# A change to a kernel

A Trainium2 kernel in raw Bass. Each change is traced through the code before it is run; then its result is given, and at the end why.

## The inputs

From the reference program:

~~~python
kernel_name = 'mk_decoder_postln_d1_seqx_r8_e80d7c'
~~~

The reference program's inputs, by name, type and shape:

~~~text
x: float32 [8, 256, 128]
ctx_1024: float32 [8, 256, 128]
L0_attn_ln_scale: float32 [128]
L0_attn_ln_bias: float32 [128]
L0_attn_qkv_kernel: float32 [128, 3, 1024]
L0_attn_out_kernel: float32 [1024, 128]
L0_xattn_Wq: float32 [128, 128]
L0_xattn_Wk: float32 [128, 128]
L0_xattn_Wv: float32 [128, 128]
L0_xattn_gru_wih: float32 [384, 128]
L0_xattn_gru_whh: float32 [384, 128]
L0_xattn_gru_bih: float32 [384]
L0_xattn_gru_bhh: float32 [384]
L0_xattn_slot_norm_w: float32 [128]
L0_xattn_input_norm_w: float32 [128]
L0_ffn_w_g: float32 [128, 8]
L0_ffn_c_fc: float32 [8, 128, 512]
L0_ffn_c_proj: float32 [8, 512, 128]
~~~

## The kernel

This version passes the check below. Parts that the changes do not touch are left out, as marked.

~~~python
from contextlib import ExitStack
import concourse.bass as bass
from concourse import mybir
F32 = mybir.dt.float32
BF16 = mybir.dt.bfloat16
I32 = mybir.dt.int32
U32 = mybir.dt.uint32
ALU = mybir.AluOpType
ACT = mybir.ActivationFunctionType
AX = mybir.AxisListType
P = 128
B8 = 8
S, B, D = 8, 256, 128
N = S * B
T = N // P
H, DH = 16, 64
HP = H // 2
# ... lines 18 to 20 left out
ITERS = 3
E, TOPK, F = 8, 2, 512
CAP = int(TOPK * 1.25 * N / E)
CAP += CAP % 2
CT = CAP // P
NT = E * CT
FC = F // P
NOWHERE = 1 << 20
OFF = -1.0e30
NEG_INF = -1.0e9
LN_EPS, RMS_EPS, SUM_EPS, OUT_EPS = 1e-6, 1e-6, 1e-6, 1e-5
def build(nc, x, ctx_in, ln_scale, ln_bias, qkv_w, out_w, Wq, Wk, Wv, wih, whh, bih, bhh,
          slot_w, input_w, w_g, c_fc, c_proj, out):
    with ExitStack() as ctx:
        def sb(name, shape, dt=F32):
            return ctx.enter_context(nc.sbuf_tensor(name, shape, dt))
        def sem(name):
            return ctx.enter_context(nc.semaphore(name))
        ps = ctx.enter_context(nc.psum_tensor("ps", [P, 8, 512], F32))
        xg = sb("xg", [P, T, D])
        ctx_t = sb("ctx_t", [P, T, D])
        wqkv = sb("wqkv", [P, 3 * H * DH])
        wo = sb("wo", [P, HP, D])
        x1T = sb("x1T", [P, N])
        x1n = sb("x1n", [P, T, D])
        h = wqkv[:, 0:N].rearrange("p (t d) -> p t d", t=T)
        kq = sb("kq", [P, N])
        vp = sb("vp", [P, T, D])
        ident = sb("ident", [P, P])
# ... lines 50 to 56 stand in the diff
        mv = sb("mv", [P, T, 2])
        var = sb("var", [P, T])
        rs = sb("rs", [P, T])
        rt = sb("rt", [P, T])
        xn = sb("xn", [P, GL, D])
        lnT = sb("lnT", [P, GL * P])
        pool_a = sb("pool_a", [P, HP * 512])
        pool_k = sb("pool_k", [P, HP * GL * 2 * P])
        pool_v = sb("pool_v", [P, GL * H * DH])
        pool_p = sb("pool_p", [P, 2 * H * P])
# ... lines 67 to 88 left out
        bias = sb("bias", [P, 4 * D], BF16)
        wg = sb("wg", [P, E])
# ... lines 91 to 113 left out
        sq_out = carve(pool_k, 8 * D)
        n_mx = sb("n_mx", [P, 2, 2])
# ... lines 116 to 132 stand in the diff
        slot_lo = sb("slot_lo", [P, TOPK * T], I32)
        hi_f = sb("hi_f", [P, TOPK * T])
        lo_f = sb("lo_f", [P, TOPK * T])
        wt = sb("wt", [P, TOPK * T])
# ... lines 137 to 148 stand in the diff
        i8 = sb("i8", [P, T, 8], U32)
        pick = sb("pick", [P, TOPK, T])
        hot = sb("hot", [P, E, TOPK * T], BF16)
        top = sb("top", [P, 3, T])
        top_m = sb("top_m", [P, T])
        expt = sb("expt", [P, 3, T])
# ... lines 155 to 161 stand in the diff
        x2_rows = nc.dram_tensor("x2_rows", [N, D], F32, kind="Internal").ap()
        results = nc.dram_tensor("results", [TOPK * N, D], F32, kind="Internal").ap()
        ld_x, ld_x_rest, ld_ctx, ld_w, ld_wo, ld_vec = (sem(n) for n in ("ld_x", "ld_x_rest", "ld_ctx", "ld_w", "ld_wo", "ld_vec"))
        pool_link = sem("pool_link")
        biases = sem("biases")
        consts = sem("consts")
        zeroed = sem("zeroed")
        dve_link = sem("dve_link")
        xn_ready = sem("xn_ready")
        b0_full, b0_free = sem("b0_full"), sem("b0_free")
        b1_full, b1_free_dve, b1_free_act = sem("b1_full"), sem("b1_free_dve"), sem("b1_free_act")
        o_full, o_free = sem("o_full"), sem("o_free")
        s_full0, s_full1, s_free0, s_free1 = sem("s_full0"), sem("s_full1"), sem("s_free0"), sem("s_free1")
        shifted, exped, probs, spread = sem("shifted"), sem("exped"), sem("probs"), sem("spread")
        pv0, pv1, ctx0, ctx1 = sem("pv0"), sem("pv1"), sem("ctx0"), sem("ctx1")
        ld_small, ld_bias, ld_in = sem("ld_small"), sem("ld_bias"), sem("ld_in")
        turned_w, w_done_dve, w_done_act = sem("turned_w"), sem("w_done_dve"), sem("w_done_act")
        c_scaled, c_rs = sem("c_scaled"), sem("c_rs")
        cT_full, cT_free, kq_full, kq_free, v_full, v_free = (sem(n) for n in ("cT_full", "cT_free", "kq_full", "kq_free", "v_full", "v_free"))
        x1_ready, x1T_full, x1T_free, h0_full, h0_free, x1n_ready = (sem(n) for n in (
            "x1_ready", "x1T_full", "x1T_free", "h0_full", "h0_free", "x1n_ready"))
        (sn_ready, t12_full, snh_ready, sB_full, negmax, exB, vr_ready, u_full, upd_ready, t3_full, updT_ready,
# ... lines 184 to 193 stand in the diff
        ld_xe, ld_we = [ld_xe0, ld_xe1], [ld_we0, ld_we1]
        xeT_full, xeT_free, fc_full, gelu_done, pr_full, eo_ready, returned0, returned1 = (sem(n) for n in (
# ... lines 196 to 202 stand in the diff
        B1_ITEMS = HP + GL
        def b0_item(sg, k):
# ... lines 205 to 207 left out
        def wait(eng, s, value):
            if not (isinstance(value, int) and value <= 0):
# ... lines 210 to 212 left out
        BLOCKS = ITERS * B8
        @block.sync
        def _(sp):
# ... lines 216 to 220 left out
            sp.dma_start(wqkv[:, :], qkv_w.rearrange("c t k -> c (t k)")).then_inc(ld_w, 16)
            load_tokens(GL, T, ld_x_rest)
            sp.dma_start(wo[:, :, :], out_w.rearrange("(h k) c -> k h c", k=P)).then_inc(ld_wo, 16)
            sp.dma_start(ctx_t[:, :, :], ctx_in.rearrange("s (t p) c -> p (s t) c", p=P)).then_inc(ld_ctx, 16)
            for k, w in enumerate((Wq, Wk, Wv)):
                sp.dma_start(w_nat[:, k, :], w).then_inc(ld_small, 16)
            sp.dma_start(w_nat[:, 3:6, :], wih.rearrange("(g p) c -> p g c", p=P)).then_inc(ld_small, 16)
            sp.dma_start(w_nat[:, 6:9, :], whh.rearrange("(g p) c -> p g c", p=P)).then_inc(ld_small, 16)
            for k in range(3):
                sp.dma_start(b_rows[k:k + 1, 0, :], bih.rearrange("(a n) -> a n", a=1)).then_inc(ld_bias, 16)
                sp.dma_start(b_rows[k:k + 1, 1, :], bhh.rearrange("(a n) -> a n", a=1)).then_inc(ld_bias, 16)
            sp.dma_start(wg[:, :], w_g).then_inc(ld_bias, 16)
            sp.wait_ge(zeroed, 4)
            for a in range(TOPK * N // (P * 8)):
                sp.dma_start(results[a * P * 8:(a + 1) * P * 8, :].rearrange("(p j) c -> p j c", j=8),
                             zeros[:, :].rearrange("p (j c) -> p j c", j=8)).then_inc(r_zeroed, 16)
            def load_weights(e, r, reuse):
                if reuse:
                    sp.wait_ge(pr_full, e - 1)
                sp.dma_start(cfc[:, r, :], c_fc[e]).then_inc(ld_we[r], 16)
                sp.dma_start(cpr[:, r, :, :], c_proj[e].rearrange("(f p) d -> p f d", p=P)).then_inc(ld_we[r], 16)
# ... lines 242 to 248 stand in the diff
                load_weights(e, e % 2, True)
            for r in range(2):
                sp.wait_ge(returned[r], 16 * NT // 2)
            for q in range(4):
                for k in range(TOPK):
                    sp.dma_start(part[k][:, 4 * q:4 * q + 4, :],
                                 results[k * N + q * 512:k * N + (q + 1) * 512, :].rearrange("(t p) c -> p t c", p=P)
# ... lines 256 to 262 stand in the diff
        def _(pool):
            pool.memset(ident[:, :], 0.0).then_inc(consts, 1)
            pool.memset(full_mask[:, :], 0.0).then_inc(consts, 1)
            pool.wait_ge(consts, 2)
            pool.affine_select(out=ident[:, :], in_=ident[:, :], compare_op=ALU.not_equal, fill=1.0,
                               base=0, pattern=[[-1, P]], channel_multiplier=1).then_inc(consts, 1)
            pool.affine_select(out=full_mask[:, :], in_=full_mask[:, :], compare_op=ALU.is_ge, fill=OFF,
                               base=0, pattern=[[-1, P]], channel_multiplier=1).then_inc(consts, 1)
            pool.wait_ge(consts, 4)
            cols = full_mask[:, :].rearrange("p (a s) -> p a s", s=S)
            pool.affine_select(out=cols, in_=cols, compare_op=ALU.is_ge, fill=OFF,
                               base=S - 1, pattern=[[S, P // S], [0, S]], channel_multiplier=-1).then_inc(consts, 1)
            pool.memset(kz[0:DH, :, :, 1, :], 0.0).then_inc(zeroed, 1)
# ... lines 276 to 290 stand in the diff
                pool.wait_ge(pool_link, count)
            pool.wait_ge(ld_bias, 112)
            pool.tensor_copy(b_sum[:, 0:D], b_rows[:, 0, 2 * D:3 * D]).then_inc(pool_link, 1)
# ... lines 294 to 300 stand in the diff
                link(4 * k + 3, pool.tensor_copy(b_cut[:, :], b_sum[:, :]))
                link(4 * k + 4, pool.tensor_scalar(b_one[:, :], b_cut[:, :], ident[0:3, k:k + 1], None, ALU.mult))
                link(4 * k + 5, pool.tensor_tensor(b_part[:, :], b_part[:, :], b_one[:, :], ALU.add))
            pool.tensor_copy(bias[0:3, :], b_part[:, :]).then_inc(biases, 1)
            pool.wait_ge(c_rs, 1)
            for g in range(4):
                rows4 = ctx_t[:, 4 * g:4 * g + 4, :]
                pool.tensor_tensor(rows4, rows4, c_r[:, 4 * g:4 * g + 4].unsqueeze(2).to_broadcast([P, 4, D]), ALU.mult
                                   ).then_inc(c_scaled, 1)
# ... lines 310 to 320 stand in the diff
                for j in range(CT):
                    c = e * CT + j
                    pool.indirect_dma_start(xe[:, r, j, :], None, x2_rows[:, :],
                                            bass.IndirectOffsetOnAxis(t_src[:, c:c + 1], 0),
                                            bounds_check=N - 1, oob_is_err=False).then_inc(ld_xe[r], 16)
            def send_back(e, r):
                pool.wait_ge(eo_ready, e + 1)
                for j in range(CT):
                    c = e * CT + j
                    pool.indirect_dma_start(results[:, :], bass.IndirectOffsetOnAxis(t_dst[:, c:c + 1], 0),
                                            eo[:, r, j, :], None, bounds_check=TOPK * N - 1, oob_is_err=False
                                            ).then_inc(returned[r], 16)
            pool.wait_ge(x2_stored, 32)
            pool.wait_ge(src_ready, 1)
            fetch(0, 0)
            fetch(1, 1)
            pool.wait_ge(r_zeroed, 16 * TOPK * N // (P * 8))
            pool.wait_ge(dst_ready, 1)
            for e in range(E):
# ... lines 340 to 345 stand in the diff
                pe.wait_ge(xn_ready, sg + 1)
                wait(pe, b0_free, b0_item(sg, 0))
# ... lines 348 to 369 left out
            def scores(sg, first, g):
# ... lines 371 to 375 left out
                for half in range(2):
                    if not (first and g == 0):
                        pe.wait_ge(s_free1 if half else s_free0, n)
# ... lines 379 to 383 left out
                    last.then_inc(s_full1 if half else s_full0, 1)
            def weigh(sg, g, first):
# ... lines 386 to 389 left out
                for half in range(2):
                    if not (first and g == 0):
                        pe.wait_ge(ctx1 if half else ctx0, n)
# ... lines 393 to 399 left out
                    last.then_inc(pv1 if half else pv0, 1)
# ... lines 401 to 459 left out
            pe.wait_ge(consts, 5)
# ... lines 461 to 533 left out
            def gates(n, b):
                pe.wait_ge(updT_ready, n + 1)
                wait(pe, npre_ready, n - 1)
                for t in range(2):
                    bank = ps[:, 4 + 2 * (b % 2) + t, :]
# ... lines 539 to 543 left out
            def step(n, k):
# ... lines 545 to 552 left out
                if 0 <= k < BLOCKS:
# ... lines 554 to 558 left out
            with pe.Fori(0, ITERS - 1) as it:
                for k in range(3, 11):
# ... lines 561 to 594 stand in the diff
                last.then_inc(xeT_full, 1)
            def expand_expert(pair, r, e):
                pe.wait_ge(ld_we[r], 32 * pair + 32)
                pe.wait_ge(xeT_free, e + 1)
                for f in range(FC):
# ... lines 600 to 603 left out
                    pe.matmul(ps[:, b0 + 1, 0:CAP - 512], w, xeT[:, r, 512:CAP], start=True, stop=True
                              ).then_inc(fc_full, 1)
# ... lines 606 to 611 stand in the diff
                        last = pe.matmul(ps[:, 6 + bank, col:col + P], hT[:, r, f, j * P:(j + 1) * P], cpr[:, r, f, :],
                                         start=(f == 0), stop=(f == FC - 1))
                last.then_inc(pr_full, 1)
            def experts(pair, final):
# ... lines 616 to 621 stand in the diff
            turn_expert(0, 0, 0)
            experts(0, False)
            with pe.Fori(1, E // 2 - 1) as pair:
                experts(pair, False)
            experts(E // 2 - 1, True)
        @block.vector
        def _(dve):
            links = [0]
            def link(ins, base=None):
                links[0] += 1
                ins.then_inc(dve_link, 1)
                dve.wait_ge(dve_link, links[0] if base is None else base + links[0])
            def rsqrt(base, a, y, t, guess=True, steps=3):
                if guess:
                    link(dve.tensor_scalar(t.bitcast(I32), a.bitcast(I32), 1, None, ALU.logical_shift_right), base)
                    link(dve.tensor_scalar(y.bitcast(I32), t.bitcast(I32), -1.0, float(0x5F3759DF), ALU.mult, ALU.add),
                         base)
                for _ in range(steps):
                    link(dve.tensor_tensor(t, y, y, ALU.mult), base)
                    link(dve.scalar_tensor_tensor(t, t, -0.5, a, ALU.mult, ALU.mult), base)
                    link(dve.scalar_tensor_tensor(y, t, 1.5, y, ALU.add, ALU.mult), base)
            def stats(g0, g1, src, eps):
                if src is not None:
# ... lines 645 to 650 stand in the diff
                link(dve.tensor_scalar(var[:, g0:g1], mv[:, g0:g1, 1], eps, None, ALU.add))
                rsqrt(None, var[:, g0:g1], rs[:, g0:g1], rt[:, g0:g1])
            def normalise_in(sg):
                wait(dve, b0_full, b0_item(sg - 1, 1))
                for g in range(GL):
                    n = GL * sg + g
                    last = dve.tensor_scalar(xn[:, g, :], xg[:, n, :], mv[:, n, 0:1],
                                             rs[:, n:n + 1] if isinstance(n, int) else rs[:, bass.ds(n, 1)],
# ... lines 659 to 679 left out
            def shift(n, g, base):
                link(dve.tensor_reduce(mx[:, :], sc[:, g % 2, :, :], AX.X, ALU.max), base)
                dve.tensor_tensor(sc[:, g % 2, :, :], sc[:, g % 2, :, :],
                                  mx[:, :].unsqueeze(2).to_broadcast([P, H, QB]), ALU.subtract).then_inc(shifted, 1)
# ... lines 684 to 697 left out
            def residual(n):
                dve.wait_ge(o_full, n + 1)
                row = xg[:, n, :]
                dve.tensor_tensor(row, row, ps[:, 7, 0:P], ALU.add).then_inc(o_free, 1)
# ... lines 702 to 715 left out
            def supergroup(sg, first, final, base):
# ... lines 717 to 771 left out
                if final:
                    dve.wait_ge(ld_in, 32)
                    dve.wait_ge(turned_w, 1)
                    dve.tensor_scalar(w_kq[:, :], ps[:, 0, 0:P], lnv[:, 3:4], None, ALU.mult).then_inc(w_done_dve, 1)
                    dve.tensor_scalar(w_v[:, :], ps[:, 0, P:2 * P], lnv[:, 3:4], None, ALU.mult).then_inc(w_done_dve, 1)
# ... lines 777 to 783 left out
            stats(0, GL, xg, LN_EPS)
            normalise_in(0)
            dve.wait_ge(consts, 5)
# ... lines 787 to 792 stand in the diff
            PER = 5 * GL
            with dve.Fori(1, SG - 1) as sg:
# ... lines 795 to 835 left out
            def scale_values(n, b, base):
# ... lines 837 to 839 left out
                dve.tensor_tensor(vr[:, b % 2, :, 0:D], vp[:, 2 * b:2 * b + 2, :],
                                  vr[:, b % 2, :, D:D + 1].to_broadcast([P, 2, D]), ALU.mult).then_inc(vr_ready, 1)
            def scale_updates(n, b, base):
# ... lines 843 to 847 left out
                dve.tensor_tensor(upd[:, b % 2, :, :], u[:, :, 0:D], r_sum[:, :].unsqueeze(2).to_broadcast([P, 2, D]),
                                  ALU.mult).then_inc(upd_ready, 1)
            def candidate(n, b, base):
# ... lines 851 to 853 left out
                dve.scalar_tensor_tensor(new[:, b % 2, :, :], tmp, 0.5, g[:, :, 0:D], ALU.mult, ALU.add
                                         ).then_inc(npre_ready, 1)
            def blend(n, b, base, final):
                dve.wait_ge(new_ready, n + 1)
                hb = h[:, 2 * b:2 * b + 2, :]
# ... lines 859 to 861 left out
                dve.scalar_tensor_tensor(hb, tmp2, 0.5, nb, ALU.mult, ALU.add).then_inc(h_ready, 1)
                if not final:
                    dve.wait_ge(h_ready, n + 1)
                    squares(2 * b, 0)
                    link(squares(2 * b + 1, 1), base)
            def step(n, k, base):
# ... lines 868 to 873 left out
                if 0 <= k - 1:
                    blend(n - 1, (k - 1) % 8, base, k - 1 >= BLOCKS - 8)
                    if (k - 1) % 4 == 3 and k - 1 < BLOCKS - 8:
                        b = (k - 1) % 8
                        slot_scale(2 * (b - 3), 2 * b + 2, base)
                if 0 <= k + 1 < BLOCKS:
                    scale_updates(n + 1, (k + 1) % 8, base)
                if 0 <= k + 2 < BLOCKS:
# ... lines 882 to 887 stand in the diff
                    last = squares(t, t // 2)
# ... lines 889 to 898 left out
            links[0] = done + PER_IT * (ITERS - 1)
# ... lines 900 to 978 stand in the diff
                dve.tensor_copy(xeT[:, r, :], src).then_inc(xeT_free, 1)
            def weigh_output(pair, e, r, reuse):
# ... lines 981 to 983 left out
                src = ps[:, 6:8, :].rearrange("p b n -> p (b n)")[:, 0:CAP].rearrange("p (j d) -> p j d", j=CT)
                w = t_wt[:, e * CT:(e + 1) * CT] if isinstance(e, int) else t_wt[:, bass.ds(e * CT, CT)]
                dve.tensor_tensor(eo[:, r, :, :], src, w.unsqueeze(2).to_broadcast([P, CT, D]), ALU.mult
                                  ).then_inc(eo_ready, 1)
            def experts(pair, reuse, final):
                for r in range(2):
                    e = 2 * pair + r
                    if not (final and r == 1):
# ... lines 992 to 1012 stand in the diff
                act.wait_ge(b0_full, b0_item(sg, 0) + 1)
                act.activation(lnT[:, :], ps[:, 0, :], ACT.Identity, bias=lnv[:, 1:2], scale=lnv[:, 0:1]
# ... lines 1015 to 1088 left out
            act.dma_start(lnv[:, 2:3], slot_w.rearrange("(p a) -> p a", a=1)).then_inc(ld_in, 16)
            act.dma_start(lnv[:, 3:4], input_w.rearrange("(p a) -> p a", a=1)).then_inc(ld_in, 16)
            act.dma_start(lnv[:, 0:1], ln_scale.rearrange("(p a) -> p a", a=1)).then_inc(ld_vec, 16)
            act.dma_start(lnv[:, 1:2], ln_bias.rearrange("(p a) -> p a", a=1)).then_inc(ld_vec, 16)
            act.wait_ge(ld_in, 32)
            act.activation(lnv[:, 4:5], lnv[:, 2:3], ACT.Copy, scale=float(D) ** -0.5).then_inc(w_done_act, 1)
# ... lines 1095 to 1133 left out
            def exponents(n, b):
# ... lines 1135 to 1137 left out
                for m in range(2):
                    last = act.activation(e_m[:, b % 2, m, :], ps[:, 1, m * 256:(m + 1) * 256], ACT.Exp,
                                          bias=n_mx[:, b % 2, m:m + 1], accum_out=den[:, b % 2, m:m + 1])
# ... lines 1141 to 1144 left out
            def half_tanh(n, b):
                act.wait_ge(g_full, n + 1)
                wait(act, h_ready, n - 1)
                act.activation(trz[:, b % 2, :, :], ps[:, 4 + 2 * (b % 2):6 + 2 * (b % 2), D:3 * D], ACT.Tanh, scale=0.5
                               ).then_inc(rz_ready, 1)
            def new_tanh(n, b):
                act.wait_ge(npre_ready, n + 1)
# ... lines 1152 to 1168 left out
            for k in range(8 * (ITERS - 1) + 3, BLOCKS + 1):
                step(k, k)
            for q in range(4):
                act.wait_ge(x2T_full, q + 1)
# ... lines 1173 to 1178 stand in the diff
                    wait(act, pr_full, e - 1)
                    b0 = 2 + 2 * (f % 2)
                    src = ps[:, b0:b0 + 2, :].rearrange("p b n -> p (b n)")[:, 0:CAP]
                    act.activation(hT[:, r, f, :], src, ACT.Gelu).then_inc(gelu_done, 1)
            def experts(pair):
                for r in range(2):
                    gelu(pair, r, 2 * pair + r)
# ... lines 1186 to 1191 stand in the diff
        'L0_ffn_c_proj']
def kernel(**inputs):
# ... lines 1194 to 1206 left out
~~~

## The check

Each version is built for the chip and then run in the instruction-level simulator with its race detector on. The run must end, and the outputs must be finite and agree with the reference within bounds. A version can fail by a data race, a semaphore race, a deadlock, NaN or inf, wrong values, a read of memory that it has not written, or a refusal by the build. The simulator fills memory that was never written with NaN and refuses most reads of bytes that still belong to an earlier tile. The race detector takes semaphore waits and drains, with what follows from them, as order. Queue order serves between TensorE's matmuls and transposes, except in the row-tile case below; on another engine it does not order a compute instruction's write after an earlier compute instruction's read, whatever the distance. It also counts as data races, when nothing orders them, two engines on one PSUM bank and 32-partition quadrant, reads included; two matmuls from different row tiles of one tiling mode into one bank and quadrant; and two Pool instructions in which different Q7 cores both read or both write the same 16 partitions, the cores being counted from each operand's start partition. A wait on an engine's compute instruction covers its earlier compute instructions. Most reads of SBUF or PSUM bytes last written under another tensor's name are refused, padding included.

## Change 1, to the kernel above

~~~diff
--- before.py
+++ after.py
@@ -50,7 +50,7 @@
         full_mask = sb("full_mask", [P, P])
         mask = sb("mask", [P, QB])
         ones_b = sb("ones_b", [P, P], BF16)
-        before = sb("before", [P, P], BF16)
+        not_before = sb("not_before", [P, P], BF16)
         zeros = sb("zeros", [P, 8 * D])
         lnv = sb("lnv", [P, 8])
         st = sb("st", [P, T, 6])
@@ -116,17 +116,19 @@
         den = sb("den", [P, 2, 2])
         r_sum = sb("r_sum", [P, 2])
         x2 = pool_v[:, 0:T * D].rearrange("p (t c) -> p t c", t=T)
-        hot_lo = pool_p[:, :].rearrange("p (q l) -> p q l", l=P)
-        hot_hi = pool_a[:, :].rearrange("p (q l) -> p q l", l=P)
+        QN = TOPK * T
+        hot_lo = pool_p[:, 0:QN * P // 2].bitcast(BF16).rearrange("p (q l) -> p q l", l=P)
+        rows_hi = pool_a[:, 0:QN * NT].bitcast(BF16).rearrange("p (q l) -> p q l", l=2 * NT)
+        wts_hi = pool_a[:, QN * NT:QN * NT * 5 // 2].bitcast(BF16).rearrange("p (q l) -> p q l", l=3 * NT)
         at[0] = 0
         xe = carve(pool_k, 2 * CAP).rearrange("p (r j c) -> p r j c", r=2, j=CT)
         xeT = carve(pool_k, 2 * CAP).rearrange("p (r n) -> p r n", r=2)
         hT = carve(pool_k, 2 * FC * CAP).rearrange("p (r f n) -> p r f n", r=2, f=FC)
         eo = pool_a[:, 0:2 * CAP].rearrange("p (r j d) -> p r j d", r=2, j=CT)
-        tile_hot = pool_v[:, T * D:T * D + TOPK * T * NT].rearrange("p (q l) -> p q l", l=NT)
+        tile_hot = pool_v[:, T * D:T * D + QN * NT // 2].bitcast(BF16).rearrange("p (q l) -> p q l", l=NT)
         part = [xg, ctx_t]
-        row_i = sb("row_i", [P, TOPK * T], I32)
-        row_f = sb("row_f", [P, TOPK * T])
+        row_i = sb("row_i", [P, TOPK * T + 1], I32)
+        row_f = sb("row_f", [P, TOPK * T + 1])
         iota_pi = sb("iota_pi", [P, P], I32)
         iota_p = sb("iota_p", [P, P])
         slot_hi = sb("slot_hi", [P, TOPK * T], I32)
@@ -137,12 +139,11 @@
         t_row = sb("t_row", [P, NT])
         t_wt = sb("t_wt", [P, NT])
         t_tmp = sb("t_tmp", [P, NT])
-        t_tmp2 = sb("t_tmp2", [P, NT])
+        w_cut = sb("w_cut", [P, 3, TOPK * T], BF16)
         t_dst = sb("t_dst", [P, NT], I32)
         t_src = sb("t_src", [P, NT], I32)
         iota_i = sb("iota_i", [P, E], I32)
         iota_e = sb("iota_e", [P, E])
-        e_base = sb("e_base", [P, E])
         seg = sb("seg", [P, E, TOPK * T])
         lg = sb("lg", [P, T, E])
         v8 = sb("v8", [P, T, 8])
@@ -155,7 +156,7 @@
         prob = sb("prob", [P, TOPK, T])
         tot = sb("tot", [P, E * TOPK * T])
         incl = sb("incl", [P, E * TOPK * T])
-        kept = sb("kept", [P, E * TOPK * T])
+        over = sb("over", [P, TOPK * T])
         slot = sb("slot", [P, TOPK * T])
         keep = sb("keep", [P, TOPK * T])
         slot_i = sb("slot_i", [P, TOPK * T], I32)
@@ -184,10 +185,12 @@
          g_full, rz_ready, npre_ready, new_ready, h_ready) = (sem(n) for n in (
              "sn_ready", "t12_full", "snh_ready", "sB_full", "negmax", "exB", "vr_ready", "u_full", "upd_ready",
              "t3_full", "updT_ready", "g_full", "rz_ready", "npre_ready", "new_ready", "h_ready"))
-        r_zeroed, x2_stored, padded, row_done, wt_done, table_full, dst_ready, src_ready = (sem(n) for n in (
-            "r_zeroed", "x2_stored", "padded", "row_done", "wt_done", "table_full", "dst_ready", "src_ready"))
-        lo_ready, hi_ready, idx_ready = sem("lo_ready"), sem("hi_ready"), sem("idx_ready")
-        x2_ready, x2T_full, x2T_free, lg_full = (sem(n) for n in ("x2_ready", "x2T_full", "x2T_free", "lg_full"))
+        r_zeroed, x2_stored, rows_a, rows_b, wts_ready, rows_full, wts_full, wts_kept, dst_ready, src_ready = (sem(n) for n in (
+            "r_zeroed", "x2_stored", "rows_a", "rows_b", "wts_ready", "rows_full", "wts_full", "wts_kept", "dst_ready", "src_ready"))
+        sum_ready, x2_scale, x2_low, x2_high, lg_kept = (sem(n) for n in ("sum_ready", "x2_scale", "x2_low", "x2_high", "lg_kept"))
+        halves_added, y_sums = sem("halves_added"), sem("y_sums")
+        lo_ready, hi_ready = sem("lo_ready"), sem("hi_ready")
+        x2T_full, x2T_free, lg_full = (sem(n) for n in ("x2T_full", "x2T_free", "lg_full"))
         hot_ready, rank_full, top_ready, expt_ready = (sem(n) for n in (
             "hot_ready", "rank_full", "top_ready", "expt_ready"))
         ld_xe0, ld_xe1, ld_we0, ld_we1 = (sem(n) for n in ("ld_xe0", "ld_xe1", "ld_we0", "ld_we1"))
@@ -196,7 +199,7 @@
             "xeT_full", "xeT_free", "fc_full", "gelu_done", "pr_full", "eo_ready", "returned0", "returned1"))
         returned = [returned0, returned1]
         ld_part = [sem(f"ld_part{q}") for q in range(4)]
-        y_ready = sem("y_ready")
+        y_ready, y_act = sem("y_ready"), sem("y_act")
         stored = sem("stored")
         block = ctx.enter_context(nc.Block())
         B0_ITEMS = 1 + HP + GL
@@ -242,7 +245,7 @@
             load_weights(0, 0, False)
             load_weights(1, 1, False)
             for half in range(2):
-                sp.wait_ge(x2_ready, 2 * half + 2)
+                sp.wait_ge(x2_high if half else x2_low, 2)
                 sp.dma_start(x2_rows[half * N // 2:(half + 1) * N // 2, :].rearrange("(t p) c -> p t c", p=P),
                              x2[:, half * T // 2:(half + 1) * T // 2, :]).then_inc(x2_stored, 16)
             for e in range(2, E):
@@ -256,7 +259,7 @@
                                  ).then_inc(ld_part[q], 16)
             out_t = out.rearrange("s (t p) c -> p (s t) c", p=P)
             for q in range(4):
-                sp.wait_ge(y_ready, q + 1)
+                sp.wait_ge(y_act if q < 2 else y_ready, q % 2 + 1)
                 sp.dma_start(out_t[:, 4 * q:4 * q + 4, :], h[:, 4 * q:4 * q + 4, :]).then_inc(stored, 16)
             sp.wait_ge(stored, 64)
         @block.gpsimd
@@ -276,15 +279,16 @@
             pool.memset(pool_p[:, :], 0.0).then_inc(zeroed, 1)
             pool.memset(zeros[:, :], 0.0).then_inc(zeroed, 1)
             pool.memset(ones_b[:, :], 1.0).then_inc(consts, 1)
-            pool.memset(before[:, :], 1.0).then_inc(consts, 1)
+            pool.memset(not_before[:, :], 0.0).then_inc(consts, 1)
             pool.memset(bias[:, :], 0.0).then_inc(consts, 1)
             pool.memset(seg[:, :, :], 1.0).then_inc(consts, 1)
             pool.wait_ge(consts, 9)
-            pool.affine_select(out=before[:, :], in_=before[:, :], compare_op=ALU.is_gt, fill=0.0,
+            pool.affine_select(out=not_before[:, :], in_=not_before[:, :], compare_op=ALU.is_gt, fill=-1.0,
                                base=0, pattern=[[1, P]], channel_multiplier=-1).then_inc(consts, 1)
             pool.memset(seg[:, :, 0:1], 0.0).then_inc(consts, 1)
             pool.iota(iota_i[:, :], pattern=[[1, E]], base=0, channel_multiplier=0).then_inc(consts, 1)
-            pool.iota(row_i[:, :], pattern=[[P, TOPK * T]], base=1, channel_multiplier=1).then_inc(consts, 1)
+            pool.iota(row_i[:, 0:TOPK * T], pattern=[[P, TOPK * T]], base=0, channel_multiplier=0).then_inc(consts, 1)
+            pool.iota(row_i[:, TOPK * T:TOPK * T + 1], pattern=[[1, 1]], base=1, channel_multiplier=1).then_inc(consts, 1)
             pool.iota(iota_pi[:, :], pattern=[[1, P]], base=0, channel_multiplier=0).then_inc(consts, 1)
             def link(count, ins):
                 ins.then_inc(pool_link, 1)
@@ -294,7 +298,7 @@
             pool.tensor_tensor(b_sum[:, D:3 * D], b_rows[:, 0, 0:2 * D], b_rows[:, 1, 0:2 * D], ALU.add).then_inc(pool_link, 1)
             link(3, pool.tensor_copy(b_sum[:, 3 * D:4 * D], b_rows[:, 1, 2 * D:3 * D]))
             link(4, pool.tensor_copy(b_cut[:, :], b_sum[:, :]))
-            pool.wait_ge(consts, 14)
+            pool.wait_ge(consts, 15)
             link(5, pool.tensor_scalar(b_part[:, :], b_cut[:, :], ident[0:3, 0:1], None, ALU.mult))
             for k in (1, 2):
                 link(4 * k + 2, pool.tensor_tensor(b_sum[:, :], b_sum[:, :], b_cut[:, :], ALU.subtract))
@@ -310,11 +314,24 @@
             for j in range(4):
                 pool.wait_ge(h0_free, j + 1)
                 pool.tensor_copy(quarter(x1n, j), quarter(h, j)).then_inc(x1n_ready, 1)
-            pool.wait_ge(h_ready, BLOCKS)
-            pool.memset(hot_hi[:, :, 2 * NT:P], 0.0).then_inc(padded, 1)
+            def second_sum(b):
+                pool.wait_ge(h_ready, BLOCKS - B8 + b + 1)
+                hb = h[:, 2 * b:2 * b + 2, :]
+                pool.tensor_tensor(hb, hb, x1n[:, 2 * b:2 * b + 2, :], ALU.add).then_inc(sum_ready, 1)
+            for b in range(5):
+                second_sum(b)
+            pool.wait_ge(x2_scale, 1)
+            for t in range(T // 2):
+                last = pool.tensor_scalar(x2[:, t, :], h[:, t, :], mv[:, t, 0:1], rs[:, t:t + 1], ALU.subtract, ALU.mult)
+                if t % 4 == 3:
+                    last.then_inc(x2_low, 1)
+                if t == 1:
+                    second_sum(5)
+                if t == 5:
+                    second_sum(6)
             pool.wait_ge(hi_ready, 1)
-            pool.tensor_tensor(hot_hi[:, :, 0:NT], tile_hot, row_f[:, :].unsqueeze(2).to_broadcast([P, TOPK * T, NT]),
-                               ALU.mult).then_inc(row_done, 1)
+            pool.tensor_tensor(rows_hi[:, :, 0:NT], tile_hot, row_f[:, 0:QN].unsqueeze(2).to_broadcast([P, QN, NT]),
+                               ALU.mult).then_inc(rows_a, 1)
             def fetch(e, r):
                 if e >= 2:
                     pool.wait_ge(xeT_full, e - 1)
@@ -340,6 +357,10 @@
                 if e + 2 < E:
                     fetch(e + 2, e % 2)
                 send_back(e, e % 2)
+            for q in range(4):
+                pool.wait_ge(ld_part[q], 32)
+                pool.tensor_tensor(xg[:, 4 * q:4 * q + 4, :], xg[:, 4 * q:4 * q + 4, :], ctx_t[:, 4 * q:4 * q + 4, :], ALU.add
+                                   ).then_inc(halves_added, 1)
         @block.tensor
         def _(pe):
             def turn_tokens(sg):
@@ -561,34 +582,47 @@
                     step(8 * it + k, k)
             for k in range(8 * (ITERS - 1) + 3, BLOCKS):
                 step(k, k)
-            for q in range(4):
-                pe.wait_ge(x2_ready, q + 1)
+            def turn_x2(q):
+                pe.wait_ge(x2_high if q >= 2 else x2_low, q % 2 + 1)
                 for k in range(4):
                     last = pe.transpose(ps[:, q, k * P:(k + 1) * P], x2[:, 4 * q + k, :], ident[:, :])
                 last.then_inc(x2T_full, 1)
-            for q in range(4):
-                pe.wait_ge(x2T_free, q + 1)
-                for k in range(4):
-                    t = 4 * q + k
-                    last = pe.matmul(ps[:, 4, t * E:(t + 1) * E], x1T[:, t * P:(t + 1) * P], wg[:, :],
+            def logits(t0, t1, bank):
+                pe.wait_ge(x2T_free, t1 // 4)
+                for t in range(t0, t1):
+                    last = pe.matmul(ps[:, bank, t * E:(t + 1) * E], x1T[:, t * P:(t + 1) * P], wg[:, :],
                                      start=True, stop=True)
-            last.then_inc(lg_full, 1)
+                last.then_inc(lg_full, 1)
+            for q in range(3):
+                turn_x2(q)
+            pe.wait_ge(npre_ready, BLOCKS - 1)
+            logits(0, 12, 4)
+            turn_x2(3)
+            logits(12, T, 5)
+            pe.wait_ge(npre_ready, BLOCKS)
             pe.wait_ge(hot_ready, 1)
             hot_flat = hot[:, :, :].rearrange("p e q -> p (e q)")
-            pe.matmul(ps[:, 5, 0:256], before[:, :], hot_flat, start=True, stop=True)
-            pe.matmul(ps[:, 6, 0:256], ones_b[:, :], hot_flat, start=True, stop=True).then_inc(rank_full, 1)
-            pe.wait_ge(padded, 1)
-            pe.wait_ge(row_done, 1)
-            pe.wait_ge(wt_done, 1)
+            pe.matmul(ps[:, 6, 0:256], ones_b[:, :], hot_flat, start=True, stop=True)
+            pe.matmul(ps[:, 7, 0:256], not_before[:, :], hot_flat, start=True, stop=True).then_inc(rank_full, 1)
+            pe.wait_ge(rows_a, 1)
+            pe.wait_ge(rows_b, 1)
             for k in range(TOPK):
                 pe.wait_ge(lo_ready, k + 1)
                 for q in range(k * T, (k + 1) * T):
-                    last = pe.matmul(ps[:, 7, 0:P], hot_lo[:, q, :], hot_hi[:, q, :], start=(q == 0),
-                                     stop=(q == TOPK * T - 1))
-            last.then_inc(table_full, 1)
+                    last = pe.matmul(ps[:, 4, 0:2 * NT], hot_lo[:, q, :], rows_hi[:, q, :], start=(q == 0),
+                                     stop=(q == QN - 1))
+            last.then_inc(rows_full, 1)
+            def weights_table():
+                pe.wait_ge(wts_ready, 1)
+                for q in range(QN):
+                    last = pe.matmul(ps[:, 6, 0:3 * NT], hot_lo[:, q, :], wts_hi[:, q, :], start=(q == 0),
+                                     stop=(q == QN - 1))
+                last.then_inc(wts_full, 1)
             def turn_expert(pair, r, e):
                 pe.wait_ge(ld_xe[r], 16 * CT * pair + 16 * CT)
                 wait(pe, xeT_free, e)
+                if isinstance(e, int) and e == 0:
+                    pe.wait_ge(x2T_free, 4)
                 for j in range(CT):
                     bank, col = divmod(j * P, 512)
                     last = pe.transpose(ps[:, bank, col:col + P], xe[:, r, j, :], ident[:, :])
@@ -606,6 +640,8 @@
             def reduce_expert(e, r):
                 pe.wait_ge(gelu_done, FC * e + FC)
                 wait(pe, eo_ready, e)
+                if isinstance(e, int) and e == 0:
+                    pe.wait_ge(wts_kept, 1)
                 for j in range(CT):
                     bank, col = divmod(j * P, 512)
                     for f in range(FC):
@@ -616,6 +652,8 @@
                 for r in range(2):
                     e = 2 * pair + r
                     expand_expert(pair, r, e)
+                    if isinstance(e, int) and e == 0:
+                        weights_table()
                     if not (final and r == 1):
                         turn_expert(pair + r, 1 - r, e + 1)
                     reduce_expert(e, r)
@@ -645,6 +683,8 @@
                     for g in range(g0, g1):
                         last = dve.bn_stats(st[:, g, :], src[:, g, :])
                     link(last)
+                if eps is None:
+                    return
                 for g in range(g0, g1):
                     last = dve.bn_aggr(mv[:, g, :], st[:, g, :])
                 link(last)
@@ -787,6 +827,11 @@
             for q in range(4):
                 last = dve.tensor_copy(mask[QB * q:QB * q + QB, :], full_mask[QB * q:QB * q + QB, QB * q:QB * q + QB])
             link(last)
+            dve.wait_ge(consts, 15)
+            dve.tensor_copy(iota_p[:, :], iota_pi[:, :])
+            dve.tensor_copy(row_f[:, :], row_i[:, :])
+            dve.tensor_copy(iota_e[:, :], iota_i[:, :])
+            dve.memset(top[:, 2, :], NEG_INF)
             dve.wait_ge(zeroed, 4)
             supergroup(0, True, False, None)
             done = links[0]
@@ -882,6 +927,36 @@
                     scale_values(n + 2, (k + 2) % 8, base)
                 if 0 <= k + 4 < BLOCKS:
                     normalise_slots(n + 4, (k + 4) % 8)
+                if isinstance(n, int) and n >= BLOCKS - 5:
+                    second_stats(n)
+            def tiles_stats(t0, t1):
+                for t in range(t0, t1):
+                    last = dve.bn_stats(st[:, t, :], h[:, t, :])
+                link(last)
+            def second_norm(t0, t1):
+                for t in range(t0, t1):
+                    last = dve.tensor_scalar(x2[:, t, :], h[:, t, :], mv[:, t, 0:1], rs[:, t:t + 1],
+                                             ALU.subtract, ALU.mult)
+                last.then_inc(x2_high, 1)
+            def second_stats(n):
+                b = n - (BLOCKS - 7)
+                if b in (2, 3, 4, 5, 6):
+                    dve.wait_ge(sum_ready, b + 1)
+                    tiles_stats(0 if b == 2 else 2 * b, 2 * b + 2)
+                if b in (3, 5):
+                    t0, t1 = (0, 8) if b == 3 else (8, 12)
+                    for t in range(t0, t1):
+                        last = dve.bn_aggr(mv[:, t, :], st[:, t, :])
+                    link(last)
+                    link(dve.tensor_scalar(var[:, t0:t1], mv[:, t0:t1, 1], OUT_EPS, None, ALU.add))
+                    rsqrt(None, var[:, t0:t1], rs[:, t0:t1], rt[:, t0:t1], True, 1)
+                if b in (4, 6):
+                    t0, t1 = (0, 8) if b == 4 else (8, 12)
+                    rsqrt(None, var[:, t0:t1], rs[:, t0:t1], rt[:, t0:t1], False, 2)
+                    if b == 4:
+                        dve.tensor_copy(rt[:, 0:8], rs[:, 0:8]).then_inc(x2_scale, 1)
+                    else:
+                        second_norm(8, 12)
             for half in range(2):
                 dve.wait_ge(h0_free, 2 * half + 2)
                 for t in range(half, T, 2):
@@ -900,79 +975,77 @@
             for k in range(8 * (ITERS - 1) + 3, BLOCKS + 1):
                 step(k, k, None)
             dve.wait_ge(h_ready, BLOCKS)
-            for q in range(4):
-                last = dve.tensor_tensor(h[:, 4 * q:4 * q + 4, :], h[:, 4 * q:4 * q + 4, :], x1n[:, 4 * q:4 * q + 4, :], ALU.add)
-            link(last)
-            stats(0, T, h, OUT_EPS)
-            for t in range(T):
-                last = dve.tensor_scalar(x2[:, t, :], h[:, t, :], mv[:, t, 0:1], rs[:, t:t + 1],
-                                         ALU.subtract, ALU.mult)
-                if t % 4 == 3:
-                    last.then_inc(x2_ready, 1)
-            dve.tensor_copy(iota_p[:, :], iota_pi[:, :])
-            dve.tensor_copy(row_f[:, :], row_i[:, :])
-            link(dve.tensor_copy(iota_e[:, :], iota_i[:, :]))
-            dve.tensor_scalar(e_base[:, :], iota_e[:, :], float(CAP), None, ALU.mult)
-            dve.memset(top[:, 2, :], NEG_INF)
-            dve.wait_ge(lg_full, 1)
-            link(dve.tensor_copy(lg[:, :, :], ps[:, 4, 0:T * E].rearrange("p (t e) -> p t e", t=T)))
-            for t in range(T):
-                last = dve.max(v8[:, t, :], lg[:, t, :])
-            link(last)
-            for t in range(T):
-                last = dve.max_index(i8[:, t, :], v8[:, t, :], lg[:, t, :])
-            link(last)
+            link(dve.tensor_tensor(h[:, 14:16, :], h[:, 14:16, :], x1n[:, 14:16, :], ALU.add))
+            stats(14, 16, h, None)
+            stats(12, 16, None, OUT_EPS)
+            second_norm(12, 16)
+            def top_two(t0, t1, bank, count):
+                dve.wait_ge(lg_full, count)
+                link(dve.tensor_copy(lg[:, t0:t1, :], ps[:, bank, t0 * E:t1 * E].rearrange("p (t e) -> p t e", e=E)))
+                for t in range(t0, t1):
+                    last = dve.max(v8[:, t, :], lg[:, t, :])
+                link(last)
+                for t in range(t0, t1):
+                    last = dve.max_index(i8[:, t, :], v8[:, t, :], lg[:, t, :])
+                link(last)
+            top_two(0, 12, 4, 1)
+            top_two(12, T, 5, 2)
             link(dve.tensor_copy(pick[:, :, :], i8[:, :, 0:TOPK].rearrange("p t k -> p k t")))
-            QN = TOPK * T
-            dve.tensor_tensor(hot[:, :, :], pick[:, :, :].rearrange("p k t -> p (k t)").unsqueeze(1).to_broadcast([P, E, QN]),
+            pick_flat = pick[:, :, :].rearrange("p k t -> p (k t)")
+            dve.tensor_tensor(hot[:, :, :], pick_flat.unsqueeze(1).to_broadcast([P, E, QN]),
                               iota_e[:, :].unsqueeze(2).to_broadcast([P, E, QN]), ALU.is_equal).then_inc(hot_ready, 1)
             link(dve.tensor_copy(top[:, 0:2, :], v8[:, :, 0:TOPK].rearrange("p t k -> p k t")))
             link(dve.tensor_tensor(top_m[:, :], top[:, 0, :], top[:, 2, :], ALU.max))
             dve.tensor_tensor(top[:, :, :], top[:, :, :], top_m[:, :].unsqueeze(1).to_broadcast([P, 3, T]), ALU.subtract
                               ).then_inc(top_ready, 1)
             dve.wait_ge(rank_full, 1)
-            link(dve.tensor_copy(tot[:, :], ps[:, 6, 0:E * QN]))
-            link(dve.tensor_tensor_scan(incl[:, :], seg[:, :, :].rearrange("p e q -> p (e q)"), tot[:, :], 0.0,
+            link(dve.tensor_tensor_scan(incl[:, :], seg[:, :, :].rearrange("p e q -> p (e q)"), ps[:, 6, 0:E * QN], 0.0,
                                         ALU.mult, ALU.add))
-            link(dve.tensor_tensor(incl[:, :], incl[:, :], tot[:, :], ALU.subtract))
-            link(dve.tensor_tensor(incl[:, :], incl[:, :], ps[:, 5, 0:E * QN], ALU.add))
-            link(dve.scalar_tensor_tensor(kept[:, :], incl[:, :], float(CAP), hot[:, :, :].rearrange("p e q -> p (e q)"),
-                                          ALU.is_lt, ALU.mult))
-            by_e = "p (e q) -> p e q"
-            link(dve.tensor_tensor(incl[:, :].rearrange(by_e, e=E), incl[:, :].rearrange(by_e, e=E),
-                                   e_base[:, :].unsqueeze(2).to_broadcast([P, E, QN]), ALU.add))
-            link(dve.tensor_tensor(incl[:, :], incl[:, :], kept[:, :], ALU.mult))
-            dve.tensor_reduce(slot[:, :], incl[:, :].rearrange("p (e q) -> p q e", e=E), AX.X, ALU.add)
-            link(dve.tensor_reduce(keep[:, :], kept[:, :].rearrange("p (e q) -> p q e", e=E), AX.X, ALU.add))
-            link(dve.scalar_tensor_tensor(slot[:, :], keep[:, :], -float(NOWHERE), slot[:, :], ALU.mult, ALU.add))
-            link(dve.tensor_scalar(slot_i[:, :], slot[:, :], float(NOWHERE), None, ALU.add))
-            dve.tensor_scalar(slot_lo[:, :], slot_i[:, :], P - 1, None, ALU.bitwise_and)
-            link(dve.tensor_scalar(slot_hi[:, :], slot_i[:, :], P.bit_length() - 1, None, ALU.logical_shift_right))
-            dve.tensor_copy(lo_f[:, :], slot_lo[:, :])
-            link(dve.tensor_copy(hi_f[:, :], slot_hi[:, :]))
+            link(dve.tensor_tensor(incl[:, :], incl[:, :], ps[:, 7, 0:E * QN], ALU.add))
+            link(dve.tensor_tensor(incl[:, :], incl[:, :], hot[:, :, :].rearrange("p e q -> p (e q)"), ALU.mult))
+            link(dve.tensor_reduce(slot[:, :], incl[:, :].rearrange("p (e q) -> p q e", e=E), AX.X, ALU.add))
+            dve.tensor_scalar(keep[:, :], slot[:, :], float(CAP), None, ALU.is_lt)
+            link(dve.tensor_scalar(over[:, :], slot[:, :], float(CAP), float(NOWHERE), ALU.is_ge, ALU.mult))
+            link(dve.scalar_tensor_tensor(slot[:, :], pick_flat, float(CAP), slot[:, :], ALU.mult, ALU.add))
+            link(dve.tensor_tensor(slot_i[:, :], slot[:, :], over[:, :], ALU.add))
+            dve.tensor_scalar(slot_hi[:, :], slot_i[:, :], P.bit_length() - 1, None, ALU.logical_shift_right)
+            link(dve.tensor_scalar(slot_lo[:, :], slot_i[:, :], P - 1, None, ALU.bitwise_and))
+            dve.tensor_copy(hi_f[:, :], slot_hi[:, :])
+            link(dve.tensor_copy(lo_f[:, :], slot_lo[:, :]))
             dve.tensor_tensor(tile_hot, hi_f[:, :].unsqueeze(2).to_broadcast([P, QN, NT]),
                               iota_p[:, 0:NT].unsqueeze(1).to_broadcast([P, QN, NT]), ALU.is_equal).then_inc(hi_ready, 1)
+            dve.wait_ge(hi_ready, 1)
+            dve.tensor_scalar(rows_hi[:, :, NT:2 * NT], tile_hot, row_f[:, QN:QN + 1], None, ALU.mult).then_inc(rows_b, 1)
+            for k in range(TOPK):
+                half = slice(k * T, (k + 1) * T)
+                dve.tensor_tensor(hot_lo[:, half, :], lo_f[:, half].unsqueeze(2).to_broadcast([P, T, P]),
+                                  iota_p[:, :].unsqueeze(1).to_broadcast([P, T, P]), ALU.is_equal).then_inc(lo_ready, 1)
+            dve.wait_ge(rows_full, 1)
+            link(dve.tensor_reduce(t_row[:, :], ps[:, 4, 0:2 * NT].rearrange("p (g n) -> p n g", g=2), AX.X, ALU.add))
+            link(dve.tensor_scalar(t_tmp[:, :], t_row[:, :], float(N), -float(N), ALU.is_gt, ALU.mult))
+            link(dve.scalar_tensor_tensor(t_tmp[:, :], t_row[:, :], -1.0, t_tmp[:, :], ALU.add, ALU.add))
+            dve.tensor_scalar(t_src[:, :], t_tmp[:, :], 0.0, None, ALU.max).then_inc(src_ready, 1)
+            dve.wait_ge(src_ready, 1)
+            link(dve.tensor_scalar(t_tmp[:, :], t_row[:, :], 0.5, float(NOWHERE), ALU.is_lt, ALU.mult))
+            dve.scalar_tensor_tensor(t_dst[:, :], t_row[:, :], -1.0, t_tmp[:, :], ALU.add, ALU.add).then_inc(dst_ready, 1)
             dve.wait_ge(expt_ready, 1)
             link(dve.scalar_tensor_tensor(top_m[:, :], expt[:, 2, :], float(E - TOPK), expt[:, 0, :], ALU.mult, ALU.add))
             link(dve.tensor_tensor(top_m[:, :], top_m[:, :], expt[:, 1, :], ALU.add))
             link(dve.reciprocal(top_m[:, :], top_m[:, :]))
             link(dve.tensor_tensor(prob[:, :, :], expt[:, 0:2, :], top_m[:, :].unsqueeze(1).to_broadcast([P, TOPK, T]), ALU.mult))
             link(dve.tensor_tensor(wt[:, :], prob[:, :, :].rearrange("p k t -> p (k t)"), keep[:, :], ALU.mult))
-            dve.wait_ge(hi_ready, 1)
-            dve.tensor_tensor(hot_hi[:, :, NT:2 * NT], tile_hot, wt[:, :].unsqueeze(2).to_broadcast([P, QN, NT]), ALU.mult
-                              ).then_inc(wt_done, 1)
-            for k in range(TOPK):
-                half = slice(k * T, (k + 1) * T)
-                dve.tensor_tensor(hot_lo[:, half, :], lo_f[:, half].unsqueeze(2).to_broadcast([P, T, P]),
-                                  iota_p[:, :].unsqueeze(1).to_broadcast([P, T, P]), ALU.is_equal).then_inc(lo_ready, 1)
-            dve.wait_ge(table_full, 1)
-            dve.tensor_copy(t_wt[:, :], ps[:, 7, NT:2 * NT])
-            link(dve.tensor_copy(t_row[:, :], ps[:, 7, 0:NT]))
-            link(dve.tensor_scalar(t_tmp[:, :], t_row[:, :], float(N), -float(N), ALU.is_gt, ALU.mult))
-            link(dve.scalar_tensor_tensor(t_tmp[:, :], t_row[:, :], -1.0, t_tmp[:, :], ALU.add, ALU.add))
-            dve.tensor_scalar(t_src[:, :], t_tmp[:, :], 0.0, None, ALU.max).then_inc(src_ready, 1)
-            link(dve.tensor_scalar(t_tmp2[:, :], t_row[:, :], 0.5, float(NOWHERE), ALU.is_lt, ALU.mult))
-            dve.scalar_tensor_tensor(t_dst[:, :], t_row[:, :], -1.0, t_tmp2[:, :], ALU.add, ALU.add).then_inc(dst_ready, 1)
+            for k in range(3):
+                link(dve.tensor_copy(w_cut[:, k, :], wt[:, :]))
+                if k < 2:
+                    link(dve.tensor_tensor(wt[:, :], wt[:, :], w_cut[:, k, :], ALU.subtract))
+                last = dve.tensor_tensor(wts_hi[:, :, k * NT:(k + 1) * NT], tile_hot,
+                                         w_cut[:, k, :].unsqueeze(2).to_broadcast([P, QN, NT]), ALU.mult)
+            last.then_inc(wts_ready, 1)
+            def keep_weights():
+                dve.wait_ge(wts_full, 1)
+                dve.tensor_reduce(t_wt[:, :], ps[:, 6, 0:3 * NT].rearrange("p (g n) -> p n g", g=3), AX.X, ALU.add
+                                  ).then_inc(wts_kept, 1)
+                dve.wait_ge(wts_kept, 1)
             def take_batch(e, r):
                 dve.wait_ge(xeT_full, e + 1)
                 src = ps[:, 0:2, :].rearrange("p b n -> p (b n)")[:, 0:CAP]
@@ -992,21 +1065,25 @@
                         take_batch(e + 1, 1 - r)
                     weigh_output(pair, e, r, reuse)
             take_batch(0, 0)
+            keep_weights()
             experts(0, False, False)
             with dve.Fori(1, E // 2 - 1) as pair:
                 experts(pair, True, False)
             experts(E // 2 - 1, True, True)
             for q in range(4):
                 g0, g1 = 4 * q, 4 * q + 4
-                dve.wait_ge(ld_part[q], 32)
-                hq = h[:, g0:g1, :]
-                link(dve.tensor_tensor(hq, xg[:, g0:g1, :], ctx_t[:, g0:g1, :], ALU.add))
-                link(dve.tensor_tensor(hq, hq, x2[:, g0:g1, :], ALU.add))
-                stats(g0, g1, h, OUT_EPS)
+                dve.wait_ge(halves_added, q + 1)
+                link(dve.tensor_tensor(h[:, g0:g1, :], xg[:, g0:g1, :], x2[:, g0:g1, :], ALU.add))
                 for t in range(g0, g1):
-                    last = dve.tensor_scalar(h[:, t, :], h[:, t, :], mv[:, t, 0:1], rs[:, t:t + 1],
-                                             ALU.subtract, ALU.mult)
-                last.then_inc(y_ready, 1)
+                    last = dve.bn_stats(st[:, t, :], h[:, t, :])
+            link(last)
+            stats(0, T, None, OUT_EPS)
+            link(dve.scalar_tensor_tensor(rt[:, 0:8], mv[:, 0:8, 0], -1.0, rs[:, 0:8], ALU.mult, ALU.mult))
+            dve.tensor_copy(var[:, 0:8], rt[:, 0:8]).then_inc(y_sums, 1)
+            for t in range(8, T):
+                last = dve.tensor_scalar(h[:, t, :], h[:, t, :], mv[:, t, 0:1], rs[:, t:t + 1], ALU.subtract, ALU.mult)
+                if t % 4 == 3:
+                    last.then_inc(y_ready, 1)
         @block.scalar
         def _(act):
             def turned(sg):
@@ -1173,6 +1250,7 @@
                 act.activation(x1T[:, 512 * q:512 * q + 512], ps[:, q, :], ACT.Copy).then_inc(x2T_free, 1)
             act.wait_ge(top_ready, 1)
             act.activation(expt[:, :, :], top[:, :, :], ACT.Exp).then_inc(expt_ready, 1)
+            act.activation(lnv[:, 5:6], lnv[:, 0:1], ACT.Gelu)
             def gelu(pair, r, e):
                 for f in range(FC):
                     act.wait_ge(fc_full, FC * e + f + 1)
@@ -1186,6 +1264,11 @@
             experts(0)
             with act.Fori(1, E // 2) as pair:
                 experts(pair)
+            act.wait_ge(y_sums, 1)
+            for t in range(8):
+                last = act.activation(h[:, t, :], h[:, t, :], ACT.Identity, bias=rt[:, t:t + 1], scale=rs[:, t:t + 1])
+                if t % 4 == 3:
+                    last.then_inc(y_act, 1)
 _INS = ['x', 'ctx_1024', 'L0_attn_ln_scale', 'L0_attn_ln_bias', 'L0_attn_qkv_kernel', 'L0_attn_out_kernel',
         'L0_xattn_Wq', 'L0_xattn_Wk', 'L0_xattn_Wv', 'L0_xattn_gru_wih', 'L0_xattn_gru_whh', 'L0_xattn_gru_bih',
         'L0_xattn_gru_bhh', 'L0_xattn_slot_norm_w', 'L0_xattn_input_norm_w', 'L0_ffn_w_g', 'L0_ffn_c_fc',
~~~

### Trace

1. The diff, hunk by hunk.
- `before` becomes `not_before`.
- `hot_lo`, `rows_hi`, `wts_hi` and `tile_hot` become bf16 views of pool_p, pool_a and pool_v; `row_i`/`row_f` gain a column; `w_cut` and `over` are new; `t_tmp2`, `e_base` and `kept` go.
- New semaphores for sums, x2 halves, tables and y.
- SP: waits on `x2_low`/`x2_high` and `y_act`/`y_ready`.
- Pool: one more iota; residual sums, x2 tiles 0..7, `rows_a`, final halves.
- PE: interleaved `turn_x2`/`logits` in banks 0..5; ranks in 6 and 7; tables in banks 4 and 6.
- DVE: `second_stats` inside late steps, two-part top-two, new slot arithmetic, split weights.
- ACT: a Gelu warm-up and output tiles 0..7.

2. Sizes. CAP=640, CT=5, NT=40, QN=32. `rows_hi` takes pool_a words 0..1279, which is 2560 bf16 = 32*80. `wts_hi` takes 1280..3199, 3840 bf16 = 32*120, inside HP*512=4096. `eo` is words 0..1279, so it meets only `rows_hi`. Its first write follows `pr_full`, after `rows_full`. `tile_hot` is 640 words = 1280 bf16 after x2's 2048. `hot_lo` is 2048 words = 32*128 bf16. SBUF shrinks overall: `kept` drops 1024 bytes and `over` adds 128.

3. Constants. Increments on `consts`: 5 through `cols`, 9 after four memsets, then affine 10, seg 11, iotas 12 to 15. Both waits for 15 match. Pool reaches 15 with only self-waits printed before it, so the early DVE wait does not close a cycle. Column 32 of `row_i` is p+1; columns 0..31 are 128q. Both halves are exact in bf16 (31*128 and at most 128).

4. Do the late DVE steps deadlock with Pool? The int steps run k=19..24, BLOCKS=24. At n=19, b=2, the wait is `sum_ready` 3. Pool's third sum needs `h_ready` 19, reached by `blend(18)` earlier in that step. n=20 needs 4 sums and `h_ready` 20. n=21 needs 5, then raises `x2_scale`. n=22 needs sum 6: Pool issues `second_sum(5)` after t=1, needing `h_ready` 22, given by `blend(21)`. n=23 needs sum 7, after t=5, needing 23. At n=24 b=7 does nothing. Every wait has an earlier supplier.

5. Do the statistics cover every tile? Tiles: b=2 covers 0..5, then 6..7, 8..9, 10..11, 12..13. Aggregation of 0..7 occurs at b=3 and of 8..11 at b=5. Rsqrt takes one step plus two in the next block, three as before. Tiles 14..15 go through `stats(14, 16, h, None)`, which returns after its link, and 12..15 aggregate next. Pool reads `rs` only after `x2_scale`; the preceding rsqrt is linked. Pool's h reads follow its sums because DVE waited for `sum_ready` 5 before `x2_scale`.

6. Could `rs`/`var` still carry slot scales? The printed `slot_scale` call needs k-1<16, and the last `normalise_slots`, block 23, precedes `second_stats` in step 19. `rs` is rewritten only at n=20, behind links that cover earlier DVE reads.

7. x2 is now written into pool_v while late blocks still run. Is pool_v live then? The carving lines for most attention buffers are left out; the printed ones use pool_k. This stays undecided.

8. PSUM. `turn_x2(0)` writes bank 0 after PE's `step(23)`. The body of PE's step is left out; `gates` waits `updT_ready`, and the range ending at 23 is consistent with gates for block 23 there, which puts the readers of banks 0..3 behind it. Bank 4 logits wait `npre_ready` 23: block 22 (b=6) used banks 4 and 5, and `half_tanh` precedes its candidate. Banks 6 and 7 wait for 24. The rows table in bank 4 follows `lo_ready`, after DVE's linked logits copy. `expand_expert(0)` reaches banks 4 and 5 at f=1. It needs xe, fetched after `src_ready`, raised after the linked `t_row` reduce. The weights table in bank 6 follows `wts_ready`, and `reduce_expert(0)` waits `wts_kept`.

9. Can that ordering hang? PE expands expert 0 after `take_batch(0, 0)`, which DVE issues after `wts_ready`. PE then builds the weights; DVE's `keep_weights` waits `wts_full` before `experts`. No arrow returns. ACT's copies need only its own steps and `x2T_full`; `logits(0, 12, 4)` needs three copies, already transposed.

10. Values. `not_before[p,i]` keeps 0 for i>p and else -1, so bank 7 holds minus the count with p>=i. The inclusive scan plus that gives earlier tiles plus p<i: the exclusive rank. Multiplying by `hot` and reducing gives the chosen rank; `over` adds 2^20, whose high part exceeds 39, leaving `tile_hot` zero. `pick*CAP` replaces `e_base`. One slot has one contributor, so row = 128q+p+1 is exact. Three bf16 cuts of the weight lose almost nothing, and t_wt is fp32. Each VectorE instruction has one PSUM input, the limit the Trainium skill's PSUM page states.

11. WAR on `t_tmp`: `dve.wait_ge(src_ready, 1)` stands before the third write. `keep`'s read of `slot` is covered by the `over` link. `rows_hi` halves from Pool and DVE are disjoint and PE waits both `rows_a` and `rows_b`. x2 storage waits count 2 on each half, matching two increments each.

12. Tail. Pool adds after `ld_part` 32; DVE waits `halves_added`. ACT computes rs*h - mean*rs after `y_sums`, with `rt` linked; DVE handles 8..15. SP waits 1 and 2 on `y_act`, then 1 and 2 on `y_ready`. The warm-up writes `lnv` column 5 from the loaded column 0, and the printed code reads column 5 nowhere.

13. No fault is found. The riskiest access is Pool's early x2 write, whose h and scale inputs are closed by `pool.wait_ge(x2_scale, 1)`; only pool_v's hidden use leaves doubt. A pass is expected.

Verdict before the run: it passes the check (chance of passing: 80 in 100).

### Result

The version failed with a data race.

~~~text
RaceCondition: Single-core race (core 0)
WRITE(wqkv) without proper synchronization with prior op READ(wqkv) which is DVE instruction #837, but this WRITE is only synchronized with DVE instructions through #836.
Prior Instruction I-3819 : DVE TENSOR_TENSOR_REDUCE wait:S[h_ready]>=R[DVE_tmp_3614] out=[dt.float32@pool_k_set+5124:[[8192, 128], [1, 128]], dt.float32@sq_set:[[16, 128], [1, 1]]] in=[dt.float32@wqkv_set:[[3072, 128], [1, 128]], dt.float32@wqkv_set:[[3072, 128], [1, 128]], 0, 1] isa_opcode=174 verify=True op_name=TENSOR_TENSOR_REDUCE rd1_en=True subdim=0 shape=CustomDveShape.TTSS imm2=0.0 row=1 perf_max=0 stateful=False 
Current Instruction I-205 :  PL TensorTensor wait:S[h_ready]>=17 out=[dt.float32@wqkv_set:[[3072, 128], [1, 256]]] in=[dt.float32@wqkv_set:[[3072, 128], [1, 256]], dt.float32@x1n_set:[[2048, 128], [1, 256]]] op=AluOpType.add  update:S[sum_ready]++1
~~~

## Trying a fix

The WRITE is Pool's `second_sum(0)`, waiting `h_ready` 17; the READ, DVE #837, is a squaring of h, which lies in wqkv. DVE is covered only through #836, likely block 16's last `blend` instruction. The rolled loop runs n = 3 to 18 with `k - 1` from 2 to 9, so `final` is false even for blocks 16 and 17. `blend` there raises `h_ready` to 17 or 18 and then still issues two `squares`. The change's `pool.wait_ge(h_ready, BLOCKS - B8 + b + 1)` counts only the blend, so blocks 16 and 17 both race. Pool needs a count raised after those reads: 19, from `blend(18)`, follows both pairs. Changing the wait adds no semaphore and leaves the loop's link counts alone.

~~~diff
--- before.py
+++ after.py
@@ -316,5 +316,5 @@
                 pool.tensor_copy(quarter(x1n, j), quarter(h, j)).then_inc(x1n_ready, 1)
             def second_sum(b):
-                pool.wait_ge(h_ready, BLOCKS - B8 + b + 1)
+                pool.wait_ge(h_ready, BLOCKS - B8 + max(b + 1, 3))
                 hb = h[:, 2 * b:2 * b + 2, :]
                 pool.tensor_tensor(hb, hb, x1n[:, 2 * b:2 * b + 2, :], ALU.add).then_inc(sum_ready, 1)
~~~

The first three sums now wait for 19, whose increment comes after the squares of blocks 16 and 17; from block 18 on, `final` is true and no squares follow. `blend(18)` precedes the `sum_ready` 3 wait within step 19, so no cycle arises, and the later counts are unchanged. The remaining risk is a fault this one hid, chiefly the early x2 writes into pool_v while left-out code may still use it. A pass is likelier than not. Chance of passing: 77 in 100.

The patched version passed the check.

The pass bears out the reported fault, at block 16; the one at block 17 follows from the same lines and was not reported apart. Nothing was run on a chip. The patch cures it, but adds slightly more order than needed: `second_sum(0)` needs only 18, after block 16's `squares`. The try states n = 3 to 18 as fact, but DVE's loop lines are left out: the range is inferred from PE's loop and from DVE's printed tail, which starts at 19. The message agrees: the READ waits for a register value, as in a rolled loop, and its address is the start of wqkv, tile 0 of h. No other place to mend shows.

## Why change 1 failed

The deciding rule comes from the check and the message: a semaphore wait on a compute instruction's increment orders the compute instructions that the producing engine issued up to the counted increment, with what that already followed, and nothing that the engine issues later. Before the change the sums stood on DVE after `dve.wait_ge(h_ready, BLOCKS)`, and `link(squares(2 * b + 1, 1), base)` kept those reads ahead of them. The hazard is real on a chip too, as engines synchronise only through semaphores; harm to the output is unclear and not run.

The trace in hindsight. Step 4 is right about deadlock, but it stopped there. It matched `h_ready` values with suppliers and closed with "Every wait has an earlier supplier". Neither it nor any other step asked whether the supplying increment was DVE's last use of those h tiles. On the order between Pool and DVE over h, step 5 asked only whether Pool's own reads follow its sums. Step 13 is the false step: it found no fault and left doubt only about pool_v, while the sums' own write to h was open.

Step 6 quoted `k-1<16` without saying which k it tests. In the rolled loop k is likely local, as in PE's printed loop, and the tail `range(8 * (ITERS - 1) + 3, BLOCKS + 1)` leaves blocks 16 and 17 to that loop. Its conclusion about the printed `slot_scale` call holds: k - 1 = 8 and 9 fail `% 4 == 3`, and in the tail k - 1 is at least 18.

The patched version passed with pool_v untouched, so the doubt that step 13 kept was not what failed.

To carry over. When a write moves to another engine behind a semaphore, look for reads and writes of the same bytes that are issued after the counted increment and that no other wait orders, and evaluate any "final" flag with the rolled loop's local index, not the block number.
